# A change to a kernel

A Trainium2 kernel in raw Bass. Each change is traced through the code before it is run; then its result is given, and at the end why.

## The inputs

The reference program's inputs, by name, type and shape:

~~~text
x: float32 [8, 128, 128]
ctx_1024: float32 [8, 128, 128]
mask_BxS2_bk0: bool [8, 128]
g_xattn: float32 [4]
g_ffn: float32 [4]
L0_xattn_Wq: float32 [128, 128]
L0_xattn_bq: float32 [128]
L0_xattn_Wk: float32 [128, 128]
L0_xattn_bk: float32 [128]
L0_xattn_Wv: float32 [128, 128]
L0_xattn_bv: float32 [128]
L0_xattn_Wo: float32 [128, 128]
L0_xattn_bo: float32 [128]
L0_ffn_router_weight: float32 [16, 128]
L0_ffn_e_bias: float32 [16]
L0_ffn_gate_w: float32 [16, 64, 128]
L0_ffn_up_w: float32 [16, 64, 128]
L0_ffn_down_w: float32 [16, 128, 64]
L0_ffn_sh_gate_w: float32 [128, 128]
L0_ffn_sh_up_w: float32 [128, 128]
L0_ffn_sh_down_w: float32 [128, 128]
L1_xattn_Wq: float32 [128, 128]
L1_xattn_bq: float32 [128]
L1_xattn_Wk: float32 [128, 128]
L1_xattn_bk: float32 [128]
L1_xattn_Wv: float32 [128, 128]
L1_xattn_bv: float32 [128]
L1_xattn_Wg: float32 [128, 128]
L1_xattn_bg: float32 [128]
L1_xattn_Wo: float32 [128, 128]
L1_xattn_bo: float32 [128]
L1_ffn_W_fc: float32 [512, 128]
L1_ffn_b_fc: float32 [512]
L1_ffn_A_fc: float32 [16, 128]
L1_ffn_B_fc: float32 [512, 16]
L1_ffn_W_proj: float32 [128, 512]
L1_ffn_b_proj: float32 [128]
L1_ffn_A_proj: float32 [16, 512]
L1_ffn_B_proj: float32 [128, 16]
L2_xattn_ln_m_w: float32 [128]
L2_xattn_ln_m_b: float32 [128]
L2_xattn_ln_l_w: float32 [128]
L2_xattn_ln_l_b: float32 [128]
L2_xattn_Wq: float32 [128, 512]
L2_xattn_Wkv: float32 [128, 1024]
L2_xattn_Wout: float32 [512, 128]
L2_ffn_gate_w: float32 [8, 128]
L2_ffn_w1: float32 [8, 128, 128]
L2_ffn_b1: float32 [8, 128]
L2_ffn_w2: float32 [8, 128, 128]
L2_ffn_b2: float32 [8, 128]
L2_ffn_w3: float32 [8, 128, 128]
L2_ffn_b3: float32 [8, 128]
L2_ffn_sw1: float32 [256, 128]
L2_ffn_sw2: float32 [256, 128]
L2_ffn_sw3: float32 [128, 256]
L3_xattn_in_proj_weight: float32 [384, 128]
L3_xattn_in_proj_bias: float32 [384]
L3_xattn_out_w: float32 [128, 128]
L3_xattn_out_b: float32 [128]
L3_ffn_gate_w: float32 [64, 128]
L3_ffn_gate_bias: float32 [64]
L3_ffn_eg_w: float32 [64, 64, 128]
L3_ffn_eu_w: float32 [64, 64, 128]
L3_ffn_ed_w: float32 [64, 128, 64]
L3_ffn_sg_w: float32 [128, 128]
L3_ffn_su_w: float32 [128, 128]
L3_ffn_sd_w: float32 [128, 128]
~~~

## The kernel

This version passes the check below. Parts that the changes do not touch are left out, as marked.

~~~python
import concourse.bass as bass
from concourse import mybir
from contextlib import ExitStack
def flamingo_kernel(nc, a, out):
    f32, f32r, bf16 = mybir.dt.float32, mybir.dt.float32r, mybir.dt.bfloat16
    ACT, ALU, X = mybir.ActivationFunctionType, mybir.AluOpType, mybir.AxisListType.X
    ds = bass.ds
    P, T, B = 128, 1024, 8
    HALF = T // 2
    BH = B // 2
    HEADS, HD = 16, 8
    QUADS = HEADS // 4
# ... lines 13 to 18 left out
    with ctx:
        def sb(name, shape, dt=f32):
            return ctx.enter_context(nc.sbuf_tensor(name, shape, dt))
        def signal(name):
            return ctx.enter_context(nc.semaphore(name))
        x = sb("x", [P, 2, HALF])
        context = sb("context", [P, 2, HALF])
        xn = sb("xn", [P, 2, HALF])
# ... lines 27 to 34 stand in the diff
        mats0, mats1, mats2, mats3 = (sb(f"mats{n}", [P, w]) for n, w in enumerate((N0, N1, N2, N3)))
        lora = sb("lora", [16, 1280])
        cols = sb("cols", [P, a["cols"].shape[1]])
        gates = sb("gates", [P, 8])
        tg = sb("tg", [P, 8])
        tgb = sb("tgb", [P, 8])
        route_bias = sb("route_bias", [P, 80])
# ... lines 42 to 50 left out
        q1 = arena[:, 0:1024].rearrange("p (c t) -> p c t", c=2)
        k1 = arena[:, 1024:2048].rearrange("p (c t) -> p c t", c=2)
        gate1 = arena[:, 2048:3072].rearrange("p (c t) -> p c t", c=2)
# ... lines 54 to 64 left out
        cen = sb("cen", [P, 2, HALF])
        sq = sb("sq", [P, 2, HALF])
        diag = sb("diag", [P, 2, HALF])
        rstd = sb("rstd", [P, 2, BH])
# ... lines 69 to 78 left out
                      for k, name in enumerate(("w_hi", "w_lo")))
        xn_hi, xn_lo, h_hi, h_lo = (
            nc.alloc_sbuf_tensor_at(name, [P, 2, HALF], f32r, offset=arena_at + 16384 + k * 4096)
            for k, name in enumerate(("xn_hi", "xn_lo", "h_hi", "h_lo")))
        select2 = sb("select2", [P, 8, 2, P], bf16)
        comb_pieces = sb("comb_pieces", [P, 8, P])
        comb_t = sb("comb_t", [P, T], f32r)
# ... lines 86 to 102 stand in the diff
        LNMW, LNMB, LNLW, LNLB, B1, B2, B3 = 18, 19, 20, 21, 22, 30, 38
        def col(n):
            return cols[:, n:n + 1]
        PER_STAGE = [8, 2, 2, 2, 8, 2, 8, 2]
        def x_count(s, c):
            return sum(PER_STAGE[:s]) + PER_STAGE[s] * (c + 1) // 2
        def u_count(s):
# ... lines 110 to 112 left out
        def latent_half(which):
            return lambda c: latents[:, BH * c:BH * c + BH, which, :]
        NORMS = []
        NORM_OF = {}
        for s in range(8):
            NORM_OF[s] = [len(NORMS)]
            NORMS.append((whole(x), whole(xn), None, ("x", s)))
            if s == 0:
                CTX_NORM = len(NORMS)
                NORMS.append((whole(context), latent_half(0), (LNMW, LNMB), ("ctx", s)))
            if s == 4:
                NORM_OF[s].append(len(NORMS))
                NORMS.append((whole(xn), latent_half(1), (LNLW, LNLB), ("xn", s)))
        A_STAGE = [0, 6]
        A_MATS = [mats0, mats3]
        A_BIAS = [(K0B, Q0B, V0B, O0B), (K3B, Q3B, V3B, O3B)]
        a_proj, a_full, a_first, a_rest, a_piece2, a_split = (
            signal(n) for n in ("a_proj", "a_full", "a_first", "a_rest", "a_piece2", "a_split"))
        a_stacked = [signal("a_stacked0"), signal("a_stacked1")]
        a_mask = signal("a_mask")
        a_vproj, a_vtok = signal("a_vproj"), signal("a_vtok")
        a_s, a_max, a_sub, a_exp, a_tr, a_ev, a_pv = (
            signal(n) for n in ("a_scores", "a_max", "a_shifted", "a_exp", "a_transposed",
                                "a_evacuated", "a_pv"))
        a_slots, a_ocopy, a_turned, a_inv, a_norm, a_back, a_ofm, a_y = (
            signal(n) for n in ("a_slots", "a_ocopy", "a_turned", "a_inverse", "a_normed", "a_back",
# ... lines 139 to 141 left out
        c_proj, c_slot, c_rec, c_norm = (signal(n) for n in ("c_proj", "c_qslot", "c_rec", "c_norm"))
        c_kq = [signal("c_evac0"), signal("c_evac1")]
        o_bias = signal("o_bias")
        w_in = [signal(f"w_in{s}") for s in range(4)]
        m_logit, m_score, m_comb, m_combT, m_combE = (
            signal(n) for n in ("m_logit", "m_score", "m_comb", "m_comb_t", "m_comb_evac"))
        m_shift = signal("m_shift")
        m_g, m_u, m_cb, m_silu, m_t, m_h, m_h_hi, m_h_lo, m_down = (
            signal(n) for n in ("m_gate", "m_up", "m_weight", "m_silu", "m_prod", "m_hidden", "m_hidden_hi",
                                "m_hidden_lo", "m_down"))
        m_w_hi, m_w_lo, m_x_hi = (signal(n) for n in ("m_w_hi", "m_w_lo", "m_x_hi"))
        m_x_lo = [signal("m_x_lo0"), signal("m_x_lo1")]
# ... lines 154 to 157 left out
        MOE = [
            dict(stage=1, E=16, G=4, TG=2, K=4, mats=mats0, at=4 * P, bias=0, tri=earlier4),
            dict(stage=7, E=64, G=8, TG=4, K=6, mats=mats3, at=4 * P, bias=16, tri=earlier8),
# ... lines 161 to 181 left out
        b_proj, b_evac, b_v, b_vev, b_s, b_p, b_tr, b_pt, b_pv, b_ctx, b_y = (
            signal(n) for n in ("b_proj", "b_evac", "b_v", "b_vev", "b_scores", "b_probs", "b_tr",
                                "b_pt", "b_pv", "b_ctx", "b_y"))
        d_lora, d_up, d_act, d_down, d_rowmax, d_max, d_w = (
            signal(n) for n in ("d_lora", "d_up", "d_act", "d_down", "d_rowmax", "d_max", "d_w"))
        w_max = sb("w_max", [P, 4])
        e_wb, e_xs, e_h1, e_x3, e_mk, e_h, e_x3b, e_u, e_x2, e_v, e_y, e_z, e_sg, e_sh, e_zd = (
            signal(n) for n in ("e_wb", "e_xs", "e_h1", "e_x3", "e_mk", "e_h", "e_x3b", "e_u", "e_x2",
                                "e_v", "e_y", "e_z", "e_sg", "e_sh", "e_zdown"))
        b_e, b_n = signal("b_exp"), signal("b_probs_normed")
        eps_col = sb("eps_col", [P, 1])
        w_stat = sb("w_stat", [P, 6])
        ROUND = 1.5 * 2.0 ** 23
        def bank2(n):
            return bank[2 + n % 6][:, :]
        def product2(n):
            c, k = n // 20, n % 20
            if k < 8:
                m, g = k // 2, k % 2
                return k2[:, m, BH * c + 2 * g:BH * c + 2 * g + 2, :], 1.0
            if k < 11:
                return q2[:, k - 8, c * HALF:c * HALF + HALF], 64 ** -0.5
            if k == 11:
                return q2_last[:, c * HALF:c * HALF + HALF], 64 ** -0.5
            return v2[:, 8 * c + k - 12, 0:8, :], 1.0
# ... lines 207 to 218 left out
        def stack(engine, inst, k):
            n = 4 * inst + k
            half = k % 2
            dst = stack_k if k < 2 else stack_q
            for piece, written in enumerate((a_first, a_piece2, a_split)):
                engine.wait_ge(written, n + 1)
                for other in range(SPLIT):
                    row = HD * (SPLIT * other + piece if k < 2 else SPLIT * piece + other)
                    engine.dma_start(dst[row:row + HD, :, half * HALF:half * HALF + HALF],
                                     pieces[:, n % 2, piece, :]).then_inc(a_stacked[n % 2], 16)
        block = ctx.enter_context(nc.Block())
        @block.sync
        def _(sp):
# ... lines 232 to 244 stand in the diff
            load(route_bias[:, :], a["route_bias"], in_consts)
            def fill(m, q):
                sp.dma_start(ring[:, (q + 3) % 4, :], m["weights"][q]).then_inc(w_in[(q + 3) % 4], 16)
            def moe_first(m):
                for q in range(4):
                    fill(m, q)
            def moe_rest(m):
# ... lines 252 to 261 left out
            sp.dma_start(stack_k[MASK_ROW:MASK_ROW + 1, :, :], mask_neg).then_inc(in_x, 16)
            stack(sp, 0, 0)
            sp.wait_ge(pool_ready, 2)
            sp.dma_start(stack_q[MASK_ROW:MASK_ROW + 1, :, :], ones16).then_inc(in_x, 16)
            stack(sp, 0, 2)
            moe_first(MOE[0])
            load(mats1[:, :], a["mats1"], in_mats1)
            load(lora[:, :], a["lora"], in_mats1)
            load(mats2[:, :], a["mats2"], in_mats2)
            load(select2[:, :, :, :], a["select2"], in_mats2)
            load(mats3[:, :], a["mats3"], in_mats3)
# ... lines 273 to 290 left out
        def _(pool):
# ... lines 292 to 302 left out
            def moe(m):
                n, q0, u0 = m["n"], m["q0"], m["u0"]
                def rest(slot, q):
                    pool.wait_ge(m_w_hi, q + 1)
                    nc.gpsimd.tensor_tensor(w_lo[:, slot, 0:384], ring[:, slot, 0:384],
                                            w_hi[:, slot, 0:384].bitcast(f32), ALU.subtract).then_inc(m_w_lo, 1)
                def hidden_rest(k, v, older):
# ... lines 310 to 312 left out
                    nc.gpsimd.tensor_tensor(h_lo[:, k % 2, :], wc[:, k % 2, :], h_hi[:, k % 2, :].bitcast(f32),
                                            ALU.subtract).then_inc(m_h_lo, 1)
# ... lines 315 to 317 left out
                nc.gpsimd.tensor_tensor(xn_lo[:, 1, :], xn[:, 1, :], xn_hi[:, 1, :].bitcast(f32),
                                        ALU.subtract).then_inc(m_x_lo[1], 1)
# ... lines 320 to 336 left out
            def attn_slots(inst, b):
                u0 = UNITS * (inst if inst < 2 else 0)
                spread = v_slots[:, :, 0:1152].rearrange("p g (h r) -> p g h r", r=144)
                src = v_tok[:, b, :] if isinstance(b, int) else v_tok[:, ds(b, 1), :].squeeze(1)
                nc.gpsimd.tensor_copy(spread[:, :, :, 0:HD],
                                      src.rearrange("p (g h d) -> p g h d", g=2, d=HD)).then_inc(a_slots, 1)
# ... lines 343 to 345 left out
            def attn(inst, base_pv, before):
                stack(pool, inst, 3)
                def batch(b, last):
# ... lines 349 to 353 left out
                    dst = xs[:, ds(b * P, P)]
                    nc.gpsimd.tensor_tensor(dst, dst, upd[:, 0:P], ALU.add).then_inc(x_updated, 1)
# ... lines 356 to 358 left out
            pool.wait_ge(in_x, 48)
# ... lines 360 to 371 left out
            with pool.Fori(0, B) as b:
                pool.wait_ge(update_ready, u_count(4) + b + 1)
                xs = x[:, :, :].rearrange("p c t -> p (c t)")
                dst = xs[:, ds(b * P, P)]
                nc.gpsimd.tensor_tensor(dst, dst, upd[:, 0:P], ALU.add).then_inc(x_updated, 1)
# ... lines 377 to 381 left out
            for e in range(8):
                for c in range(2):
# ... lines 384 to 388 left out
                    nc.gpsimd.tensor_tensor(cen[:, c, :], cen[:, c, :], wc[:, c, :], ALU.add)\
# ... lines 390 to 399 left out
        def _(pe):
            mm = nc.tensor.matmul
            def norm_stats(i, c):
                src, dst, affine, (kind, s) = NORMS[i]
                if kind == "x" and s > 0:
                    pe.wait_ge(x_updated, x_count(s - 1, c))
                if kind == "x" and s == 0:
                    pe.wait_ge(in_x, 48)
                if kind == "xn":
# ... lines 409 to 424 stand in the diff
            def norm_rest(i):
                for c in range(2):
                    norm_var(i, c)
                for c in range(2):
                    norm_spread(i, c)
            def norm(i):
                norm_means(i)
                norm_rest(i)
            def prep(inst, k):
                n = 4 * inst + k
                w = A_MATS[inst][:, (0 if k < 2 else P):(P if k < 2 else 2 * P)]
                src = context if k < 2 else xn
                if k >= 2:
                    pe.wait_ge(ln_out, 2 * NORM_OF[A_STAGE[inst]][0] + k - 1)
                if n >= 2:
                    pe.wait_ge(a_first, n - 1)
                mm(bank[6 + k % 2][:, :], w, src[:, k % 2, :], start=True, stop=True).then_inc(a_proj, 1)
            def attn_v(inst):
                for c in range(2):
                    for j in range(BH):
                        last = mm(bank[4 + c][:, j * P:j * P + P], context[:, c, j * P:j * P + P],
                                  A_MATS[inst][:, 2 * P:3 * P], start=True, stop=True)
                    last.then_inc(a_vproj, 1)
            def units(base, bb, scores, probs_v, tail):
                def transposes(b, u):
# ... lines 450 to 452 left out
                    for j in range(4):
                        last = nc.tensor.transpose(bank[2 + u % 2][:, j * P:j * P + P],
                                                   wb[:, u % 2, j * P:j * P + P], ident[:, :])
# ... lines 456 to 475 left out
            def attn(inst):
# ... lines 477 to 480 left out
                if inst == 0:
                    pe.wait_ge(ln_out, 2 * CTX_NORM + 2)
                if inst == 0:
                    pe.wait_ge(in_x, 80)
                    pe.wait_ge(in_consts, 64)
# ... lines 486 to 507 left out
                def tail(b, u):
                    if u == 1:
# ... lines 510 to 512 left out
                        for g in range(2):
                            last = nc.tensor.transpose(bank[5][:, g * P:g * P + P], o_sb[:, g, :], ident[:, :])
                        last.then_inc(a_turned, 1)
                    if u == 2:
# ... lines 517 to 519 left out
                        nc.tensor.transpose(bank[6][:, 0:P], o_tok[:, :], ident[:, :]).then_inc(a_back, 1)
# ... lines 521 to 527 left out
            def bias_through_o(inst):
                vb = A_BIAS[inst][2]
                mm(bank[7][:, 0:1], A_MATS[inst][:, 3 * P:4 * P], col(vb), start=True, stop=True)\
                    .then_inc(o_bias, 1)
            def moe(m):
                n, u0, q0 = m["n"], m["u0"], m["q0"]
                for c in range(2):
                    pe.wait_ge(ln_out, 2 * NORM_OF[m["stage"]][0] + c + 1)
                    for j in range(BH):
                        last = mm(bank[4 + c][:, j * P:j * P + P], xn[:, c, j * P:j * P + P],
# ... lines 538 to 557 left out
                def combine_t(c):
# ... lines 559 to 561 left out
                    for j in range(BH):
                        last = nc.tensor.transpose(bank[4 + c][:, j * P:j * P + P],
                                                   comb_pieces[:, BH * c + j, :], ident[:, :])
# ... lines 565 to 584 left out
                for c in range(2):
                    down(3, c, c, u0 + c, start=True)
                combine_t(0)
                gate_up(*FIRST_ORDER[1], 1, u0 + 3, q0 + 1 + FIRST_ORDER[1][0], True)
                pe.wait_ge(m_combE, 4 * n + 1)
                for k in range(2):
                    weight(*FIRST_ORDER[k], k)
# ... lines 592 to 600 stand in the diff
            prep(0, 2)
            prep(0, 3)
            norm_means(CTX_NORM)
            attn_v(0)
            norm_rest(CTX_NORM)
            pe.wait_ge(a_vtok, 2)
            pe.wait_ge(a_first, 4)
            bias_through_o(0)
            attn(0)
            norm(NORM_OF[1][0])
            moe(MOE[0])
            w = mats1
            pe.wait_ge(in_mats1, 32)
# ... lines 614 to 620 stand in the diff
                    last = mm(bank[4 + c][:, j * P:j * P + P], context[:, c, j * P:j * P + P],
                              w[:, 2 * P:3 * P], start=True, stop=True)
# ... lines 623 to 632 stand in the diff
                for j in range(BH):
                    last = mm(bank[c][:, j * P:j * P + P], q1[:, c, j * P:j * P + P],
                              k1[:, c, j * P:j * P + P], start=True, stop=True)
                last.then_inc(b_s, 1)
            pe.wait_ge(b_vev, 2)
            for c in range(2):
                pe.wait_ge(b_n, c + 1)
                for j in range(BH):
                    last = nc.tensor.transpose(bank[4 + c][:, j * P:j * P + P],
                                               wb[:, c, j * P:j * P + P], ident[:, :])
                last.then_inc(b_tr, 1)
            for c in range(2):
                pe.wait_ge(b_pt, c + 1)
                for j in range(BH):
                    last = mm(bank[6 + c][:, j * P:j * P + P], v1[:, BH * c + j, :],
                              wc[:, c, j * P:j * P + P], start=True, stop=True)
                last.then_inc(b_pv, 1)
            pe.wait_ge(b_evac, 6)
            mm(bank[2][:, :], lora[:, 0:P], lora[:, P:5 * P], start=True, stop=True).then_inc(d_lora, 1)
            for j in range(4):
                last = mm(bank[3][:, j * P:j * P + P], lora[:, 5 * P + j * P:5 * P + j * P + P],
                          lora[:, 9 * P:10 * P], start=True, stop=True)
            last.then_inc(d_lora, 1)
            for c in range(2):
# ... lines 657 to 664 stand in the diff
                f, c = m_ // 2, m_ % 2
                if m_ >= 4:
                    pe.wait_ge(d_act, m_ - 3)
                mm(bank[2 + m_ % 4][:, :], mats1[:, (5 + f) * P:(6 + f) * P], xn[:, c, :],
                   start=True, stop=True).then_inc(d_up, 1)
            up(0)
            up(1)
# ... lines 672 to 678 left out
            w = mats2
            pe.wait_ge(in_mats2, 32)
            i0, i2 = NORM_OF[4]
            norm(i0)
            norm(i2)
            pe.wait_ge(update_ready, u_count(4))
            n = 0
            def put(n):
                if n >= 6:
                    pe.wait_ge(c_kq[n % 2], (n - 6) // 2 + 1)
                return bank[2 + n % 6]
            flat = latents[:, :, :, :].rearrange("p b s t -> p (b s t)")
            for c in range(2):
                pe.wait_ge(ln_out, 2 * i2 + c + 1)
                for m_ in range(4):
                    for g in range(2):
                        gg = 2 * c + g
                        mm(put(n)[:, :], w[:, (4 + m_) * P:(5 + m_) * P],
                           flat[:, gg * 512:gg * 512 + 512], start=True, stop=True).then_inc(c_proj, 1)
                        n += 1
                for m_ in range(4):
                    mm(put(n)[:, :], w[:, m_ * P:(m_ + 1) * P],
                       latents[:, BH * c:BH * c + BH, 1, :], start=True, stop=True)\
# ... lines 702 to 732 left out
            def tail2(b, u):
                if u == 2:
                    pe.wait_ge(c_norm, 2 * b + 2)
                    pe.wait_ge(a_ofm, B + b)
                    for g in range(4):
                        last = nc.tensor.transpose(bank[6][:, g * P:g * P + P], o_sb[:, g, :], ident[:, :])
# ... lines 739 to 748 left out
            pe.wait_ge(in_mats3, 16)
# ... lines 750 to 753 left out
            norm(NORM_OF[5][0])
            for c in range(2):
                pe.wait_ge(ln_out, 2 * NORM_OF[5][0] + c + 1)
                for j in range(BH):
                    last = mm(bank[4 + c][:, j * P:j * P + P], xn[:, c, j * P:j * P + P],
# ... lines 759 to 767 left out
            def combine_t2(c):
                pe.wait_ge(m_comb, 2 + c + 1)
                for j in range(BH):
                    last = nc.tensor.transpose(
                        bank[4 + c][:, :].bitcast(bf16)[:, j * P:j * P + P],
                        comb_pieces2[:, BH * c + j, :], ident_bf[:, :])
                last.then_inc(m_combT, 1)
            for f in range(2):
                for c in range(2):
# ... lines 777 to 779 left out
                    mm(bank[c][:, :], w[:, (17 + f) * P:(18 + f) * P], xn[:, c, :],
                       start=True, stop=True).then_inc(e_h1, 1)
                    mm(bank[2 + c][:, :], w[:, (19 + f) * P:(20 + f) * P], xn[:, c, :],
# ... lines 783 to 825 left out
            norm(NORM_OF[6][0])
# ... lines 827 to 833 left out
            attn(1)
            norm(NORM_OF[7][0])
            moe(MOE[1])
        @block.scalar
        def _(act):
            fn = nc.scalar.activation
# ... lines 840 to 852 stand in the diff
            def prep(inst, k):
                n = 4 * inst + k
                bias = col(A_BIAS[inst][0] if k < 2 else A_BIAS[inst][1])
                act.wait_ge(a_proj, n + 1)
                if n >= 2:
                    act.wait_ge(a_rest, n - 1)
                    act.wait_ge(a_stacked[n % 2], 144 * (n // 2))
                fn(wa[:, k % 2, :], bank[6 + k % 2][:, :], ACT.Identity, bias=bias).then_inc(a_full, 1)
                fn(pieces[:, n % 2, 0, :], bank[6 + k % 2][:, :], ACT.Identity, bias=bias)\
                    .then_inc(a_first, 1)
            def v_token_major(inst):
                for c in range(2):
                    act.wait_ge(a_vproj, 2 * inst + c + 1)
                    fn(v_tok[:, BH * c:BH * c + BH, :], bank[4 + c][:, :], ACT.Copy).then_inc(a_vtok, 1)
            def update(s, src, n, width):
                if n is not None:
                    act.wait_ge(x_updated, n)
                if s in (0, 2, 3, 6):
                    fn(upd[:, 0:width], src, ACT.Identity, bias=tgb[:, s:s + 1], scale=tg[:, s:s + 1])\
                        .then_inc(update_ready, 1)
                else:
                    fn(upd[:, 0:width], src, ACT.Copy, scale=tg[:, s:s + 1]).then_inc(update_ready, 1)
            def units(base, s, before, scale, y_before, turned):
                width = P if turned is not None else 4 * P
                def exp(b, u):
# ... lines 878 to 880 left out
                    fn(wb[:, u % 2, :], wa[:, u % 2, :], ACT.Exp, scale=scale).then_inc(a_exp, 1)
                def evac(b, u):
# ... lines 883 to 885 left out
                    fn(wc[:, u % 2, :], bank[2 + u % 2][:, :], ACT.Copy).then_inc(a_ev, 1)
                def copy_o(b):
# ... lines 888 to 890 left out
                    fn(o_sb[:, 0:2, :], bank[4][:, 0:2 * P], ACT.Copy).then_inc(a_ocopy, 1)
                def copy_back(b):
# ... lines 893 to 895 left out
                    fn(o_fm[:, 0:width // P, :], bank[6][:, 0:width], ACT.Copy).then_inc(a_ofm, 1)
# ... lines 897 to 919 left out
            def moe(m):
                n, u0, q0, s = m["n"], m["u0"], m["q0"], m["stage"]
                def split(slot, pair, fills, used):
# ... lines 923 to 925 left out
                    fn(w_hi[:, slot, :], ring[:, slot, :], ACT.Copy).then_inc(m_w_hi, 1)
                def scores(c):
                    act.wait_ge(m_logit, 4 * n + c + 1)
                    fn(rt[:, c, 0:4 * m["E"]].rearrange("p (t e) -> p t e", t=4),
                       bank[4 + c][:, :].rearrange("p (t e) -> p t e", t=4)[:, :, 0:m["E"]],
                       ACT.Sigmoid).then_inc(m_score, 1)
                def silu(k, v, older):
# ... lines 933 to 935 left out
                    fn(wa[:, k % 2, :], bank[k % 2][:, :], ACT.Silu).then_inc(m_silu, 1)
                def hidden(k, v, older):
# ... lines 938 to 941 left out
                    fn(h_hi[:, k % 2, :], wc[:, k % 2, :], ACT.Copy).then_inc(m_h_hi, 1)
                def weights_out(c):
                    act.wait_ge(m_combT, 4 * n + c + 1)
                    fn(comb_t[:, c * HALF:c * HALF + HALF], bank[4 + c][:, :], ACT.Copy)\
                        .then_inc(m_combE, 1)
                nc.scalar.preload_act_table(ACT.Sigmoid)
                split(3, q0, 1, None if n == 0 else u0)
                split(0, q0 + 1, 1, None)
                for c in range(2):
                    act.wait_ge(ln_out, 2 * NORM_OF[s][0] + c + 1)
                    fn(xn_hi[:, c, :], xn[:, c, :], ACT.Copy).then_inc(m_x_hi, 1)
# ... lines 953 to 973 left out
                            split(0, None, 2, v + FIRST_LAST_USE[0] + 1)
                        hidden(k, v + k, True)
                        if k in (1, 2) and not first:
                            split(k + 1, None, i + (1 if k == 1 else 2), v - 8 + LAST_USE[k + 1] + 1)
                        if k in (5, 6) and not (first or last):
                            split(k - 5, None, i + 2, v + LAST_USE[k - 5] + 1)
# ... lines 980 to 986 stand in the diff
            prep(0, 1)
            norm_rest(0)
            prep(0, 2)
            norm_means(CTX_NORM)
            v_token_major(0)
            norm_rest(CTX_NORM)
            nc.scalar.preload_act_table(ACT.Exp)
            prep(0, 3)
            act.wait_ge(tgb_ready, 3)
            act.wait_ge(tg_ready, 1)
            units(0, 0, 0, SCALE_A, 0, 0)
            norm(NORM_OF[1][0])
            moe(MOE[0])
            norm(NORM_OF[2][0])
# ... lines 1001 to 1013 stand in the diff
            for c in range(2):
                act.wait_ge(b_tr, c + 1)
                fn(wc[:, c, :], bank[4 + c][:, :], ACT.Copy).then_inc(b_pt, 1)
            for c in range(2):
                act.wait_ge(b_y, c + 1)
                update(2, bank[c][:, :], x_count(1, 1) + c, HALF)
            norm(NORM_OF[3][0])
            nc.scalar.preload_act_table(GELU)
            for n in range(8):
# ... lines 1023 to 1025 left out
                fn(hidden1(n), bank[2 + n % 4][:, :], GELU, bias=col(FCB + n // 2)).then_inc(d_act, 1)
# ... lines 1027 to 1029 left out
            for i in NORM_OF[4]:
                norm(i)
            for n in range(0, 40, 2):
                act.wait_ge(c_proj, n + 1)
                dst, scale = product2(n)
                fn(dst, bank2(n), ACT.Copy, scale=scale).then_inc(c_kq[0], 1)
            nc.scalar.preload_act_table(ACT.Exp)
            units(UNITS, 4, 14, 1.0, B, None)
            norm(NORM_OF[5][0])
# ... lines 1039 to 1041 left out
            for c in range(2):
                act.wait_ge(m_shift, c + 1)
                fn(rt[:, c, 0:32], rt[:, c, 0:32], ACT.Exp).then_inc(m_score, 1)
            for k in range(4):
# ... lines 1046 to 1048 left out
                fn(wb[:, k % 2, :], bank[k % 2][:, :], ACT.Silu).then_inc(e_sg, 1)
            def weights2_out(c):
                act.wait_ge(m_combT, 2 + c + 1)
                fn(comb_t2[:, c * HALF:c * HALF + HALF], bank[4 + c][:, :].bitcast(bf16)[:, 0:HALF],
# ... lines 1053 to 1055 left out
            for c in range(2):
                act.wait_ge(e_zd, 3 + c)
                fn(cen[:, c, :], bank[6 + c][:, :], ACT.Copy).then_inc(e_z, 1)
            for k in range(16):
# ... lines 1060 to 1063 left out
                fn(wb[:, c, :], bank[c][:, :], ACT.Silu, bias=col(B1 + e)).then_inc(e_h, 1)
# ... lines 1065 to 1069 left out
                fn(sq[:, c, :], bank[2 + c][:, :], ACT.Identity, bias=col(B3 + e)).then_inc(e_x3b, 1)
            norm(NORM_OF[6][0])
# ... lines 1072 to 1077 left out
            norm(NORM_OF[7][0])
            moe(MOE[1])
        @block.vector
        def _(dve):
            v = nc.vector
            chain = [0]
            def link(ins):
                chain[0] += 1
                ins.then_inc(dve_chain, 1)
                dve.wait_ge(dve_chain, chain[0])
            def add_gated(s, c, y):
                v.scalar_tensor_tensor(x[:, c, :], y, tg[:, s:s + 1], x[:, c, :], ALU.mult, ALU.add)\
                    .then_inc(x_updated, 1)
            def add_update(s, c):
# ... lines 1092 to 1121 stand in the diff
            def norm(i):
                norm_means(i)
                norm_rest(i)
            def prep(inst, k):
                n = 4 * inst + k
                rest = (sq if n in (4, 5) else wb)[:, k % 2, :]
                dve.wait_ge(a_full, n + 1)
                dve.wait_ge(a_first, n + 1)
                v.tensor_tensor(rest, wa[:, k % 2, :], pieces[:, n % 2, 0, :], ALU.subtract)\
# ... lines 1131 to 1134 left out
                v.tensor_tensor(pieces[:, n % 2, 2, :], rest, pieces[:, n % 2, 1, :],
                                ALU.subtract).then_inc(a_split, 1)
            def units(base, heads, extra):
                def unit(b, u):
# ... lines 1139 to 1145 left out
                    v.tensor_tensor(wa[:, u % 2, :].rearrange("p (h k) -> p h k", h=heads), s,
                                    row_max[:, u % 2, 0:heads].unsqueeze(2)
                                    .to_broadcast([P, heads, 512 // heads]), ALU.subtract)\
# ... lines 1149 to 1154 left out
            def attn(inst):
                base, tb = (0 if inst == 0 else 2 * UNITS), B * inst
                yb = 2 * B * inst
                def divide(b):
# ... lines 1159 to 1166 left out
                    v.tensor_tensor(o_tok[:, :].rearrange("p (h d) -> p h d", h=HEADS), o[:, :, 0, :],
                                    o_inv[:, :].unsqueeze(2).to_broadcast([P, HEADS, HD]), ALU.mult)\
# ... lines 1169 to 1174 left out
            def attn2():
# ... lines 1176 to 1181 left out
                def finish(b, p):
# ... lines 1183 to 1190 left out
                    v.tensor_tensor(o_sb[:, 2 * p:2 * p + 2, :].rearrange("p g (h d) -> p (g h) d", d=64),
                                    o[:, :, 0, :], o_inv[:, 0:4].unsqueeze(2).to_broadcast([P, 4, 64]),
                                    ALU.mult).then_inc(c_norm, 1)
# ... lines 1194 to 1209 left out
            def ranks(vals, g, tri, s0):
# ... lines 1211 to 1213 left out
                mine = vals.unsqueeze(3).to_broadcast(shape)
                other = vals.unsqueeze(2).to_broadcast(shape)
# ... lines 1216 to 1218 left out
                link(v.tensor_tensor(same, same, tri[:, :, :].unsqueeze(1).to_broadcast(shape), ALU.mult))
# ... lines 1220 to 1225 left out
            def split_weights(comb, e, c):
                dst = comb_pieces[:, BH * c:BH * c + BH, :]
                link(v.tensor_copy(dst[:, :, 0:e].bitcast(f32r), comb))
                return v.tensor_tensor(dst[:, :, e:2 * e].bitcast(f32r), comb, dst[:, :, 0:e], ALU.subtract)
            def split_weights2(comb, e, c, tmp):
                rest = grid(tmp, e)
                dst = comb_pieces2[:, BH * c:BH * c + BH, :]
                link(v.tensor_copy(dst[:, :, 0:e], comb))
                link(v.tensor_tensor(rest, comb, dst[:, :, 0:e], ALU.subtract))
                link(v.tensor_copy(dst[:, :, e:2 * e], rest))
                return v.tensor_tensor(dst[:, :, 2 * e:3 * e], rest, dst[:, :, e:2 * e], ALU.subtract)
            def route_groups(m, c):
# ... lines 1238 to 1240 left out
                bias = route_bias[:, m["bias"]:m["bias"] + E].unsqueeze(1).to_broadcast([P, 4, E])
                biased = grid(2, E)
                link(v.tensor_tensor(biased, score, bias, ALU.add))
# ... lines 1244 to 1263 left out
            def route_top(m, c):
                E, G, K = m["E"], m["G"], m["K"]
# ... lines 1266 to 1272 left out
                for t in range(4):
                    ins = v.tensor_tensor(ext[:, t, 0:E].rearrange("p (g s) -> p g s", g=G),
                                          groups[:, t, :, :],
                                          keep[:, t, :].unsqueeze(2).to_broadcast([P, G, size]), ALU.mult)
# ... lines 1277 to 1286 left out
            def route_weights(m, c):
# ... lines 1288 to 1292 left out
                link(v.tensor_tensor(picked, weight, chosen, ALU.mult))
# ... lines 1294 to 1297 left out
                link(v.tensor_tensor(picked, picked, total.unsqueeze(2).to_broadcast([P, 4, E]), ALU.mult))
                if n == 0:
                    link(v.tensor_scalar(picked, picked, 2.5, None, ALU.mult))
                split_weights(picked, E, c).then_inc(m_comb, 1)
            def moe(m):
                n, u0 = m["n"], m["u0"]
                def products(k, unit, weighed, older):
# ... lines 1305 to 1309 left out
                    if weighed:
                        v.tensor_tensor(wb[:, par, :], wa[:, par, :], bank[2 + par][:, :], ALU.mult)\
# ... lines 1312 to 1314 left out
                        v.tensor_tensor(wc[:, par, :], wb[:, par, :], bank[4 + par][:, :], ALU.mult)\
                            .then_inc(m_h, 1)
                    else:
                        v.tensor_tensor(wc[:, par, :], wa[:, par, :], bank[2 + par][:, :], ALU.mult)\
                            .then_inc(m_h, 1)
                dve.wait_ge(m_x_hi, 2 * n + 1)
                v.tensor_tensor(xn_lo[:, 0, :], xn[:, 0, :], xn_hi[:, 0, :].bitcast(f32), ALU.subtract)\
# ... lines 1322 to 1334 left out
                def round_(i, first, last):
                    for k in range(4 if first else 0, 8):
                        products(k, u0 + 2 + 8 * i + k, True, True)
                    if last:
# ... lines 1339 to 1341 left out
                        dve.wait_ge(m_h_lo, unit)
                        v.tensor_tensor(h_lo[:, 1, :], wc[:, 1, :], h_hi[:, 1, :].bitcast(f32),
                                        ALU.subtract).then_inc(m_h_lo, 1)
                over_rounds(dve, m, round_)
                for c in range(2):
                    dve.wait_ge(m_down, u0 + m["units"] - (2 if c == 0 else 0))
# ... lines 1348 to 1361 stand in the diff
            v.memset(comb_pieces[:, :, :], 0.0)
            dve.wait_ge(tg_ready, 1)
            v.tensor_tensor(tgb[:, 2:3], tg[:, 2:3], col(O1B), ALU.mult).then_inc(tgb_ready, 1)
            v.tensor_tensor(tgb[:, 3:4], tg[:, 3:4], col(PROJB), ALU.mult).then_inc(tgb_ready, 1)
            dve.wait_ge(in_x, 80)
            norm_rest(CTX_NORM)
            prep(0, 3)
            dve.wait_ge(o_bias, 1)
            v.tensor_scalar(tgb[:, 0:1], bank[7][:, 0:1], col(O0B), tg[:, 0:1], ALU.add, ALU.mult)\
                .then_inc(tgb_ready, 1)
            attn(0)
            norm(NORM_OF[1][0])
# ... lines 1374 to 1380 left out
            def quantisation_steps():
                dve.wait_ge(d_max, 1)
                link(v.tensor_scalar(scale, w_max[:, 2:4], 1.0 / 127.0, None, ALU.mult))
                v.reciprocal(inv, scale)
                link(v.tensor_scalar(neg, scale, -1.0, None, ALU.mult))
            def fake_quantise(n):
                w = mats1[:, (5 + 4 * n) * P:(9 + 4 * n) * P]
                s1, i1_, n1 = scale[:, n:n + 1], inv[:, n:n + 1], neg[:, n:n + 1]
                q, e = sq[:, 0, :], sq[:, 1, :]
                link(v.tensor_scalar(q, w, i1_, None, ALU.mult))
                link(v.scalar_tensor_tensor(e, q, n1, w, ALU.mult, ALU.add))
                link(v.scalar_tensor_tensor(q, e, i1_, q, ALU.mult, ALU.add))
                link(v.tensor_scalar(q, q, ROUND, ROUND, ALU.add, ALU.subtract))
                link(v.tensor_scalar(q, q, 127.0, -128.0, ALU.min, ALU.max))
                link(v.scalar_tensor_tensor(e, q, s1, w, ALU.mult, ALU.subtract))
                link(v.tensor_tensor(w, w, e, ALU.add))
            dve.wait_ge(in_mats1, 32)
            largest_weights()
            norm(NORM_OF[2][0])
            quantisation_steps()
            for c in range(2):
                dve.wait_ge(b_v, c + 1)
                v.tensor_copy(v1[:, BH * c:BH * c + BH, :], bank[4 + c][:, :]).then_inc(b_vev, 1)
            fake_quantise(0)
            for c in range(2):
                s = bank[c][:, :].rearrange("p (b k) -> p b k", b=BH)
                wide = [P, BH, P]
                dve.wait_ge(b_s, c + 1)
                link(v.tensor_reduce(row_max[:, c, :], s, X, ALU.max))
                v.tensor_tensor(wa[:, c, :].rearrange("p (b k) -> p b k", b=BH), s,
                                row_max[:, c, :].unsqueeze(2).to_broadcast(wide),
                                ALU.subtract).then_inc(b_p, 1)
            for c in range(2):
                e = wb[:, c, :].rearrange("p (b k) -> p b k", b=BH)
# ... lines 1415 to 1417 left out
                v.tensor_tensor(e, e, row_max[:, c, :].unsqueeze(2).to_broadcast(wide), ALU.mult)\
                    .then_inc(b_n, 1)
            fake_quantise(1)
            for c in range(2):
                dve.wait_ge(b_pv, c + 1)
                dve.wait_ge(b_evac, 5 + c)
                v.scalar_tensor_tensor(wa[:, c, :], bank[6 + c][:, :], col(V1B), gate1[:, c, :],
                                       ALU.add, ALU.mult).then_inc(b_ctx, 1)
            for c in range(2):
                add_update(2, c)
            for n in range(2):
                w = mats1[:, (5 + 4 * n) * P:(9 + 4 * n) * P]
                dve.wait_ge(d_lora, n + 1)
                v.scalar_tensor_tensor(w, bank[2 + n][:, :], 2.0, w, ALU.mult, ALU.add)\
                    .then_inc(d_w, 1)
            norm(NORM_OF[3][0])
            for c in range(2):
                add_update(3, c)
            for i in NORM_OF[4]:
                norm(i)
            for n in range(1, 40, 2):
                dve.wait_ge(c_proj, n + 1)
                dst, scale = product2(n)
                v.tensor_scalar(dst, bank2(n), scale, None, ALU.mult).then_inc(c_kq[1], 1)
            attn2()
            v.memset(comb_pieces[:, :, 0:64], 0.0)
            norm(NORM_OF[5][0])
            def softmax_route(c):
# ... lines 1446 to 1449 left out
                v.tensor_tensor(grid(c, 8), logits, top.unsqueeze(2).to_broadcast([P, 4, 8]),
                                ALU.subtract).then_inc(m_shift, 1)
            def pick(c):
# ... lines 1453 to 1456 left out
                link(v.tensor_tensor(score, score, total.unsqueeze(2).to_broadcast([P, 4, 8]), ALU.mult))
                rank = ranks(score, 8, earlier8, 4)
                v.tensor_scalar(comb_pieces2[:, BH * c:BH * c + BH, 24:32], rank, 1.5, None, ALU.is_lt)
                split_weights2(score, 8, c, 8).then_inc(m_comb, 1)
            def shared(k):
# ... lines 1462 to 1465 left out
                v.tensor_tensor(wc[:, k % 2, :], wb[:, k % 2, :], bank[2 + k % 2][:, :], ALU.mult)\
# ... lines 1467 to 1475 left out
            def late(k):
# ... lines 1477 to 1481 left out
                v.scalar_tensor_tensor(wc[:, c, :], bank[6][:, :], col(B2 + e), diag[:, c, :],
                                       ALU.add, ALU.mult).then_inc(e_v, 1)
            def weighed(k):
# ... lines 1485 to 1488 left out
                v.tensor_tensor(wa[:, c, :], xn[:, c, :], bank[4][:, :], ALU.mult).then_inc(e_xs, 1)
# ... lines 1490 to 1492 left out
            for k in range(16):
# ... lines 1494 to 1500 left out
                v.tensor_tensor(diag[:, c, :], sq[:, c, :], bank[5][:, :], ALU.mult).then_inc(e_u, 1)
            late(15)
            for c in range(2):
                dve.wait_ge(e_y, 15 + c)
                add_gated(5, c, cen[:, c, :])
            norm(NORM_OF[6][0])
# ... lines 1507 to 1509 left out
            v.tensor_scalar(tgb[:, 6:7], bank[7][:, 0:1], col(O3B), tg[:, 6:7], ALU.add, ALU.mult)\
                .then_inc(tgb_ready, 1)
            attn(1)
            norm(NORM_OF[7][0])
# ... lines 1514 to 1520 left out
    I = {name: _np.asarray(value) for name, value in inputs.items()}
    P, T, D, HEADS, HD = 128, 1024, 128, 16, 8
# ... lines 1523 to 1591 left out
def _constants(np, ml):
    P = 128
# ... lines 1594 to 1600 left out
    def earlier(n):
        return np.broadcast_to(np.tril(np.ones((n, n), np.float32), -1).reshape(1, n * n), (P, n * n))
    return {
        "ident": np.eye(P, dtype=np.float32),
# ... lines 1605 to 1608 left out
~~~

## The check

Each version is built for the chip and then run in the instruction-level simulator with its race detector on. The run must end, and the outputs must be finite and agree with the reference within bounds. A version can fail by a data race, a semaphore race, a deadlock, NaN or inf, wrong values, a read of memory that it has not written, or a refusal by the build. The simulator fills memory that was never written with NaN and refuses most reads of bytes that still belong to an earlier tile.

## Change 1, to the kernel above

~~~diff
--- before.py
+++ after.py
@@ -27,8 +27,8 @@
         latents = sb("latents", [P, B, 2, P])
         ident = sb("ident", [P, P])
         ident_bf = sb("ident_bf", [P, P], bf16)
-        ones = sb("ones", [P, P])
-        mean_w = sb("mean_w", [P, P])
+        mean_w = sb("mean_w", [P, 1])
+        centre = sb("centre", [P, P])
         earlier4 = sb("earlier4", [P, 4, 4])
         earlier8 = sb("earlier8", [P, 8, 8])
         N0, N1, N2, N3 = (a[f"mats{n}"].shape[1] for n in range(4))
@@ -86,17 +86,17 @@
         comb_t2 = nc.alloc_sbuf_tensor_at("comb_t2", [P, T], bf16, offset=nc.sbuf_base - 4 * T)
         comb_pieces2 = comb_pieces[:, :, 0:64].bitcast(bf16)
         bank = [ctx.enter_context(nc.psum_tensor(f"bank{n}", [P, 512], f32)) for n in range(8)]
-        in_ctx, in_x, in_consts, in_mats1, in_mats2, in_mats3 = (
-            signal(n) for n in ("in_ctx", "in_x", "in_consts", "in_mats1", "in_mats2", "in_mats3"))
+        in_ident, in_ctx, in_x, in_consts, in_mats1, in_mats2, in_mats3 = (
+            signal(n) for n in ("in_ident", "in_ctx", "in_x", "in_consts", "in_mats1", "in_mats2", "in_mats3"))
         prepared = signal("prepared")
         pool_ready = signal("pool_ready")
         tg_ready, tgb_ready = signal("tg_ready"), signal("tgb_ready")
         x_updated = signal("x_updated")
         update_ready = signal("update_ready")
         out_stored = signal("out_stored")
-        ln_mean, ln_cen, ln_sq, ln_var, ln_std, ln_inv, ln_diag, ln_spread, ln_out = (
-            signal(n) for n in ("ln_mean", "ln_cen", "ln_sq", "ln_var", "ln_std", "ln_inv",
-                                "ln_diag", "ln_spread", "ln_out"))
+        ln_centred, ln_cen, ln_sq, ln_var, ln_std, ln_inv, ln_spread, ln_out = (
+            signal(n) for n in ("ln_centred", "ln_cen", "ln_sq", "ln_var", "ln_std", "ln_inv",
+                                "ln_spread", "ln_out"))
         dve_chain = signal("dve_chain")
         K0B, Q0B, V0B, O0B, K3B, Q3B, V3B, O3B = range(8)
         Q1B, K1B, V1B, G1B, O1B, FCB, PROJB = 8, 9, 10, 11, 12, 13, 17
@@ -232,13 +232,13 @@
             def load(dst, src, done):
                 sp.dma_start(dst, src).then_inc(done, 16)
             halves = "p (c t) -> p c t"
+            load(ident[:, :], a["ident"], in_ident)
             load(x[:, :, :], a["x_t"].rearrange(halves, c=2), in_x)
             load(context[:, :, :], a["ctx_t"].rearrange(halves, c=2), in_ctx)
             load(mats0[:, :], a["mats0"], in_ctx)
             load(gates[:, :], a["gates"], in_x)
             load(mask_words[:, :], a["mask"], in_x)
             load(cols[:, :], a["cols"], in_ctx)
-            load(ident[:, :], a["ident"], in_ctx)
             load(ident_bf[:, :], a["ident_bf"], in_consts)
             load(earlier4[:, :, :], a["earlier4"].rearrange("p (i j) -> p i j", i=4), in_consts)
             load(earlier8[:, :, :], a["earlier8"].rearrange("p (i j) -> p i j", i=8), in_consts)
@@ -409,16 +409,19 @@
                     pe.wait_ge(ln_out, 2 * NORM_OF[4][0] + c + 1)
                 if i > 0:
                     pe.wait_ge(ln_out, 2 * (i - 1) + c + 1)
-                mm(bank[c][:, :], mean_w[:, :], src(c), start=True, stop=True).then_inc(ln_mean, 1)
+                mm(bank[c][:, :], centre[:, :], src(c), start=True, stop=True).then_inc(ln_centred, 1)
             def norm_var(i, c):
                 pe.wait_ge(ln_sq, 2 * i + c + 1)
                 for j in range(BH):
-                    last = mm(bank[c][:, j * P:j * P + P], sq[:, c, j * P:j * P + P], mean_w[:, :],
+                    last = mm(bank[2 + c][:, j:j + 1], sq[:, c, j * P:j * P + P], mean_w[:, :],
                               start=True, stop=True)
                 last.then_inc(ln_var, 1)
             def norm_spread(i, c):
-                pe.wait_ge(ln_diag, 2 * i + c + 1)
-                mm(bank[c][:, :], ones[:, :], diag[:, c, :], start=True, stop=True).then_inc(ln_spread, 1)
+                pe.wait_ge(ln_inv, 2 * i + c + 1)
+                for j in range(BH):
+                    last = nc.tensor.transpose(bank[2 + c][:, j * P:j * P + P],
+                                               rstd[:, c, j:j + 1].to_broadcast([P, P]), ident[:, :])
+                last.then_inc(ln_spread, 1)
             def norm_means(i):
                 for c in range(2):
                     norm_stats(i, c)
@@ -592,9 +595,9 @@
                 over_rounds(pe, m, round_)
                 for k in (6, 7):
                     down(*ORDER[k], k, u0 + m["units"] - 8 + k, stop=(k == 7))
-            pe.wait_ge(in_ctx, 64)
             pe.wait_ge(prepared, 3)
             norm_means(0)
+            pe.wait_ge(in_ctx, 48)
             prep(0, 0)
             prep(0, 1)
             norm_rest(0)
@@ -614,7 +617,7 @@
             norm(NORM_OF[2][0])
             pe.wait_ge(x_updated, x_count(1, 1))
             for c in range(2):
-                mm(bank[2 + c][:, :], w[:, P:2 * P], context[:, c, :], start=True, stop=True)\
+                mm(bank[6 + c][:, :], w[:, P:2 * P], context[:, c, :], start=True, stop=True)\
                     .then_inc(b_proj, 1)
             for c in range(2):
                 for j in range(BH):
@@ -623,10 +626,10 @@
                 last.then_inc(b_v, 1)
             for c in range(2):
                 pe.wait_ge(ln_out, 2 * NORM_OF[2][0] + c + 1)
-                mm(bank[6 + c][:, :], w[:, 0:P], xn[:, c, :], start=True, stop=True).then_inc(b_proj, 1)
+                mm(bank[2 + c][:, :], w[:, 0:P], xn[:, c, :], start=True, stop=True).then_inc(b_proj, 1)
             for c in range(2):
                 pe.wait_ge(b_evac, c + 1)
-                mm(bank[2 + c][:, :], w[:, 3 * P:4 * P], xn[:, c, :], start=True, stop=True)\
+                mm(bank[6 + c][:, :], w[:, 3 * P:4 * P], xn[:, c, :], start=True, stop=True)\
                     .then_inc(b_proj, 1)
             for c in range(2):
                 pe.wait_ge(b_evac, 3 + c)
@@ -657,8 +660,9 @@
                 pe.wait_ge(b_ctx, c + 1)
                 mm(bank[c][:, :], w[:, 4 * P:5 * P], wa[:, c, :], start=True, stop=True)\
                     .then_inc(b_y, 1)
-            norm(NORM_OF[3][0])
+            norm_means(NORM_OF[3][0])
             pe.wait_ge(d_w, 2)
+            norm_rest(NORM_OF[3][0])
             for c in range(2):
                 pe.wait_ge(ln_out, 2 * NORM_OF[3][0] + c + 1)
             def up(m_):
@@ -840,13 +844,13 @@
             def norm_means(i):
                 nc.scalar.preload_act_table(ACT.Sqrt)
                 for c in range(2):
-                    act.wait_ge(ln_cen, 2 * i + c + 1)
-                    fn(sq[:, c, :], cen[:, c, :], ACT.Square).then_inc(ln_sq, 1)
+                    act.wait_ge(ln_centred, 2 * i + c + 1)
+                    fn(sq[:, c, :], bank[c][:, :], ACT.Square).then_inc(ln_sq, 1)
             def norm_rest(i):
                 for c in range(2):
                     act.wait_ge(ln_var, 2 * i + c + 1)
-                    fn(rstd[:, c, :], bank[c][:, :].rearrange("p (j m) -> p j m", j=BH)[:, :, 0],
-                       ACT.Sqrt, bias=eps_col[:, :]).then_inc(ln_std, 1)
+                    fn(rstd[:, c, :], bank[2 + c][:, 0:BH], ACT.Sqrt, bias=eps_col[:, :])\
+                        .then_inc(ln_std, 1)
             def norm(i):
                 norm_means(i)
                 norm_rest(i)
@@ -980,7 +984,7 @@
                 over_rounds(act, m, round_)
             act.wait_ge(in_x, 48)
             fn(tg[:, :], gates[:, :], ACT.Tanh).then_inc(tg_ready, 1)
-            act.wait_ge(in_ctx, 64)
+            act.wait_ge(in_ctx, 48)
             act.wait_ge(prepared, 3)
             norm_means(0)
             prep(0, 0)
@@ -1001,13 +1005,13 @@
             nc.scalar.preload_act_table(ACT.Sigmoid)
             for c in range(2):
                 act.wait_ge(b_proj, c + 1)
-                fn(k1[:, c, :], bank[2 + c][:, :], ACT.Identity, bias=col(K1B)).then_inc(b_evac, 1)
+                fn(k1[:, c, :], bank[6 + c][:, :], ACT.Identity, bias=col(K1B)).then_inc(b_evac, 1)
             for c in range(2):
                 act.wait_ge(b_proj, 3 + c)
-                fn(q1[:, c, :], bank[6 + c][:, :], ACT.Identity, bias=col(Q1B)).then_inc(b_evac, 1)
+                fn(q1[:, c, :], bank[2 + c][:, :], ACT.Identity, bias=col(Q1B)).then_inc(b_evac, 1)
             for c in range(2):
                 act.wait_ge(b_proj, 5 + c)
-                fn(gate1[:, c, :], bank[2 + c][:, :], ACT.Sigmoid, bias=col(G1B)).then_inc(b_evac, 1)
+                fn(gate1[:, c, :], bank[6 + c][:, :], ACT.Sigmoid, bias=col(G1B)).then_inc(b_evac, 1)
             for c in range(2):
                 act.wait_ge(b_p, c + 1)
                 fn(wb[:, c, :], wa[:, c, :], ACT.Exp).then_inc(b_e, 1)
@@ -1092,30 +1096,24 @@
                 dve.wait_ge(update_ready, u_count(s) + c + 1)
                 v.tensor_tensor(x[:, c, :], x[:, c, :], upd[:, :], ALU.add).then_inc(x_updated, 1)
             def norm_means(i):
-                src = NORMS[i][0]
                 for c in range(2):
-                    dve.wait_ge(ln_mean, 2 * i + c + 1)
+                    dve.wait_ge(ln_sq, 2 * i + c + 1)
                     if i > 0:
                         dve.wait_ge(ln_out, 2 * (i - 1) + c + 1)
-                    v.tensor_tensor(cen[:, c, :], src(c), bank[c][:, :], ALU.subtract).then_inc(ln_cen, 1)
+                    v.tensor_copy(cen[:, c, :], bank[c][:, :]).then_inc(ln_cen, 1)
             def norm_rest(i):
                 _, dst, affine, _ = NORMS[i]
                 for c in range(2):
                     n = 2 * i + c + 1
                     dve.wait_ge(ln_std, n)
                     v.reciprocal(rstd[:, c, :], rstd[:, c, :]).then_inc(ln_inv, 1)
-                    dve.wait_ge(ln_inv, n)
-                    wide = [P, BH, P]
-                    v.tensor_tensor(diag[:, c, :].rearrange("p (j m) -> p j m", j=BH),
-                                    ident[:, :].unsqueeze(1).to_broadcast(wide),
-                                    rstd[:, c, :].unsqueeze(2).to_broadcast(wide), ALU.mult)\
-                        .then_inc(ln_diag, 1)
                 for c in range(2):
                     dve.wait_ge(ln_spread, 2 * i + c + 1)
+                    dve.wait_ge(ln_cen, 2 * i + c + 1)
                     if affine is None:
-                        v.tensor_tensor(dst(c), cen[:, c, :], bank[c][:, :], ALU.mult).then_inc(ln_out, 1)
+                        v.tensor_tensor(dst(c), cen[:, c, :], bank[2 + c][:, :], ALU.mult).then_inc(ln_out, 1)
                     else:
-                        link(v.tensor_tensor(cen[:, c, :], cen[:, c, :], bank[c][:, :], ALU.mult))
+                        link(v.tensor_tensor(cen[:, c, :], cen[:, c, :], bank[2 + c][:, :], ALU.mult))
                         v.tensor_scalar(dst(c), cen[:, c, :].rearrange("p (b t) -> p b t", b=BH),
                                         col(affine[0]), col(affine[1]), ALU.mult, ALU.add)\
                             .then_inc(ln_out, 1)
@@ -1348,14 +1346,15 @@
                     add_gated(m["stage"], c, bank[6 + c][:, :])
             v.memset(mean_w[:, :], 1.0 / P).then_inc(prepared, 1)
             v.memset(eps_col[:, :], EPS).then_inc(prepared, 1)
-            v.memset(ones[:, :], 1.0).then_inc(prepared, 1)
+            dve.wait_ge(in_ident, 16)
+            v.tensor_scalar(centre[:, :], ident[:, :], 1.0 / P, None, ALU.subtract).then_inc(prepared, 1)
             v.memset(ones16, 1.0).then_inc(a_mask, 1)
             dve.wait_ge(in_x, 48)
             v.tensor_scalar(mask_neg, mask_u8, -1e30, None, ALU.mult).then_inc(a_mask, 1)
             norm_means(0)
             prep(0, 0)
             prep(0, 1)
-            dve.wait_ge(in_ctx, 64)
+            dve.wait_ge(in_ctx, 48)
             norm_rest(0)
             prep(0, 2)
             norm_means(CTX_NORM)
~~~

### Trace

1. Hunks in order.
   - Buffers: `ones` goes, `mean_w` shrinks to [P, 1], `centre` [P, P] arrives.
   - Semaphores: `in_ident` arrives; `ln_mean` and `ln_diag` go; `ln_centred` arrives.
   - Sync: the `ident` load moves to the front, on `in_ident`.
   - PE norm: the mean matmul becomes a centring one into bank[c]; the variance goes to columns of bank[2 + c]; the spread becomes four transposes into bank[2 + c].
   - PE start: `in_ctx` 48, waited on after `norm_means(0)`.
   - Stage 2: k and gate move to banks 6 and 7, q to banks 2 and 3. Stage 3: `d_w` is waited on between the norm halves.
   - ACT: squares from bank[c], takes the root from bank[2 + c][:, 0:4], waits for 48, and swaps stage 2 banks.
   - DVE: copies bank[c] to `cen`, multiplies by bank[2 + c], builds `centre`.

2. Arithmetic. `v.tensor_scalar(centre, ident, 1.0 / P, None, ALU.subtract)` gives I − 1/128, which is symmetric, so the matmul gives src minus its column mean. The variance matmul has stationary sq[:, 128 tokens] and moving [128, 1], giving a [128, 1] column per j. Four `start=True` writes in one bank clear bits, not data, as the Trainium skill's PSUM page states; none of them accumulates, so columns 0..3 survive. The transpose input holds rstd[t] in every column, so out[m, t] = rstd[t]. The values are right.

3. Operand rules. Does the step-0 broadcast or a one-column fp32 output break a rule? Partitions still come from dim 0, outputs are fp32 in PSUM, and each DVE instruction has at most one PSUM tensor input. `v.tensor_tensor(dst(c), cen, bank[2 + c])` also has one. Nothing illegal appears.

4. Start-up counts. `in_ctx` receives context, mats0 and cols: 3 × 16 = 48, matching PE, ACT and DVE. `in_consts` has ident_bf, earlier4, earlier8 and route_bias, 64, unchanged. `prepared` reaches 3 only after DVE waited for `in_ident` 16, so PE's read of `ident` is covered through `prepared`. Left-out pool waits cannot be checked.

5. First norm by hand (i = 0). PE: centred 1, 2. ACT: `ln_sq` 1, 2. DVE waits for `ln_sq` c + 1 before it copies bank[c], so ACT and DVE never read that bank together. PE then does prep 0 and 1, and var waits `ln_sq`. ACT writes rstd, `ln_std`; DVE inverts, `ln_inv`; PE transposes over the variance columns only after `ln_inv`, hence after ACT read them. DVE multiplies, `ln_out`. No cycle: each engine's order is means, prep, rest. For i = 1, centred matmul c waits for `ln_out` c + 1, which follows both readers of bank[c].

6. `sq` lost a guard: ACT used to wait for `ln_cen`, a DVE increment, and now waits only for PE. Can ACT overwrite `sq` while DVE still uses it? `fake_quantise` uses it in stage 2; norm 3's stats wait for `x_updated` from `add_update(2, c)`, later on DVE than the linked quantise chain. Stage 5's `diag = sq * bank[5]` precedes `add_gated(5, c)`, on which norm 6 waits. The bodies of `largest_weights` and the site of prep(1, 0) are left out, so those uses cannot be closed.

7. Banks 2 and 3 now belong to the norm as well; each neighbour needs a check. attn(0) writes bank[2 + u % 2] after `pe.wait_ge(ln_out, 2 * CTX_NORM + 2)`: both halves are read. Norm 1 follows ACT's evacuations in ACT order through `ln_sq`. moe waits for both `ln_out` values in its logit loop before the printed FIRST_ORDER uses of those banks. Norm 2 follows `add_gated(1, c)`, after the last products.

8. Stage 2. k goes to banks 6 and 7 after `x_updated` x_count(1, 1), when `add_gated` has read both. q for c = 0 goes to bank[2] after `ln_out` 2i + 1, which is exactly the half that used bank[2]; c = 1 likewise with bank[3]. gate into bank[6 + c] waits `b_evac` c + 1. pv into bank[6 + c] waits `b_pt`, an ACT increment after the gate evacuations; ACT is strict FIFO. lora writes banks 2 and 3 after `b_evac` 6, past q's 3 and 4. These agree.

9. Stage 3. lora's results stay in banks 2 and 3 until DVE's `d_w`; `pe.wait_ge(d_w, 2)` stands before the variance writes. DVE issues the `d_w` work before norm(3), so no cycle arises. `up` then waits for both `ln_out` halves.

10. Stage 4. `norm(i0)`, `norm(i2)`, then `for c in range(2): pe.wait_ge(ln_out, 2 * i2 + c + 1)` and `mm(put(n)[:, :], ...)`, where `put` returns `bank[2 + n % 6]` and waits only for n >= 6.
    - c = 0, n = 0 (m_ = 0, g = 0): PE has waited for `ln_out` = 2·i2 + 1, so DVE's c = 0 read of bank[2] is done. bank[2] is safe.
    - n = 1 (m_ = 0, g = 1): PE writes bank[3] with no further wait. bank[3] holds the spread of i2 for c = 1, which DVE reads in `link(v.tensor_tensor(cen[:, c, :], cen[:, c, :], bank[2 + c][:, :], ALU.mult))`. That read comes after the increment to 2·i2 + 1 in DVE order, and its own `ln_out` is 2·i2 + 2, which PE waits for only at c = 1, n = 20.

11. Does anything else order those two? `pe.wait_ge(update_ready, u_count(4))` counts ACT's earlier updates and stands before the loop. `c_kq` is first waited on at n = 6. `ln_spread` runs the wrong way, from PE to DVE. No edge exists. The earlier version spread into bank[0] and bank[1], which `put` never returns; the move to bank[2 + c] creates the overlap.

12. Timing also favours contact: at the c = 0 increment DVE proceeds to the c = 1 multiply on bank[3], while PE does one 512-column matmul into bank[2] and then bank[3]. The PSUM page forbids a TensorE write and a VectorE read on the same bank and quadrant together; besides, overwritten spread values would corrupt latents c = 1.

13. Later places, briefly. Stage 5's printed logit loop waits for both `ln_out` halves before the matmuls of the `e_h1` loop use banks 0 to 3. moe(1) has the same waits as moe(0). Left-out lines in attn(1) are not judged.

14. Weighing: no build refusal, no bad count and no cycle showed up in the printed lines. The unordered pair, PE's n = 1 write of bank[3] against DVE's c = 1 read in norm i2, is certain on every schedule as a missing edge, and the race detector is expected to report it before any output is compared. The forecast is a data race.

Verdict before the run: it fails with a data race (chance of passing: 4 in 100).

### Result

The version failed with a data race.

~~~text
PsumBankConflict: PSUM bank conflict (core 0): PE WRITE(bank3) and the earlier DVE READ(bank3) both use PSUM bank 3, partitions 0-31, and nothing orders them: the earlier instruction is DVE instruction #295 and engine PE is only synchronized with DVE instructions through #294.
Prior Instruction I-6779 : DVE TensorTensor wait:S[ln_cen]>=14 out=[dt.float32@cen_set+512:[[1024, 128], [1, 512]]] in=[dt.float32@cen_set+512:[[1024, 128], [1, 512]], dt.float32@bank3_set:[[512, 128], [1, 512]]] op=AluOpType.mult  update:S[dve_chain]++1
Current Instruction I-2078 :  PE Matmult out=[dt.float32@bank3_set:[[512, 128], [1, 512]]] in=[dt.float32@latents_set+512:[[2048, 128], [1, 512]], dt.float32@mats2_set+512:[[2944, 128], [1, 128]]] start_tensor_calc=True stop_tensor_calc=True tile_size=(128, 128) tile_position=(0, 0)  update:S[c_proj]++1
~~~

## Trying a fix

Steps 10 and 11 found this. DVE's multiply on `bank3_set`, which waits for `ln_cen` 14 = 2·6 + 2, is norm i2 = 6, c = 1; PE's matmul with the `mats2_set` weights and `latents_set+512` is `put(1)`, held only by `ln_out` 13. PE must wait for 14 first.

~~~diff
--- before.py
+++ after.py
@@ -694,5 +694,5 @@
             flat = latents[:, :, :, :].rearrange("p b s t -> p (b s t)")
             for c in range(2):
-                pe.wait_ge(ln_out, 2 * i2 + c + 1)
+                pe.wait_ge(ln_out, 2 * i2 + 2)
                 for m_ in range(4):
                     for g in range(2):
~~~

Waiting for `ln_out` 14 puts both DVE spread reads, banks 2 and 3, before the first projection. DVE and ACT run norm i2 before any `c_proj` wait, so no cycle arises and no count changes. The other printed uses of banks 2 and 3 wait for the matching half or for both. The remaining risk is a later fault in stages 4 to 7 that this one hid, chiefly reuse of `sq` or the norm banks around left-out lines. Chance of passing: 86 in 100.

The patched version passed the check.

The run confirms that the patched version passes the simulator's check; it was not run on a chip. The patch cures the fault with slightly more order than needed: n = 0 writes bank 2, for which `ln_out` 13 sufficed, and in the c = 0 pass only n = 1 needs 14. It gives up the overlap of n = 0 with DVE's c = 1 multiply. The c = 1 pass now repeats a wait already met. The change itself stays whole.

## Why change 1 failed

The rule that decides the case, from the Trainium skill's PSUM page, is that two engines may not touch one bank and quadrant unordered. Before the change the spread lay in banks 0 and 1, which `put` never hands out, so a wait per half was enough there. On a chip, a write and a read that meet in the bank raise `PSUM_COLLISION` and the read can return wrong data; a write that lands before the read overwrites the spread.

The trace in hindsight. Steps 10 and 11 decided it and hold.

Step 12's "Timing also favours contact" is an estimate; the missing edge is what the message shows. Steps 4, 6 and 13 left places open for unprinted lines: the pool waits, `largest_weights`, prep(1, 0) and attn(1). The patched version's pass settles these for the simulator only, since its patch alters nothing but one stage 4 wait.

To carry over. When a change moves a shared temporary to other PSUM banks, list every later writer of those banks and check that some wait orders it after the last reader of that very bank, and check likewise that the temporary's own writes come after the earlier users of its new banks; a wait for half 0 frees only the bank of half 0, while a rotating allocator may already take the other.
